# A change to a kernel

A Trainium2 kernel in raw Bass. Each change is traced through the code before it is run; then its result is given, and at the end why.

## The inputs

From the reference program:

~~~python
kernel_name = 'mk_prb_d1_jaxref_r4_00393f'
_drawn_inputs = setup_inputs
def setup_inputs(seed: int=0):
    np.random.seed(seed)
    _w = jnp.asarray
    def _L0_attn_setup():
        import jax, jax.numpy as jnp
        import numpy as np
        NUM_HEADS = 16
        EPS = 1e-05
        key = jax.random.key(seed)
        k1, k2, k3 = jax.random.split(key, 3)
        b, n, d = (2, 512, 256)
        x = jax.random.normal(k1, (b, n, d), dtype=jnp.float32)
        wqkv = jax.random.normal(k2, (d, 3 * d), dtype=jnp.float32) * (1.0 / np.sqrt(d))
        wo = jax.random.normal(k3, (d, d), dtype=jnp.float32) * (1.0 / np.sqrt(d))
        return {'x': x, 'wqkv': wqkv, 'wo': wo}
    _L0_attn_in = _L0_attn_setup()
    def _L0_ffn_setup():
        import jax, jax.numpy as jnp
        import numpy as np
        from jax import lax
        H = 256
        E = 8
        E_MLP = E - 4
        TOP_K = 2
        I = 128
        KC = 4
        SHARED_SCALE = 1.0
        key = jax.random.key(seed)
        ks = jax.random.split(key, 8)
        B, S = (4, 1024)
        s_h = 1.0 / np.sqrt(H)
        s_i = 1.0 / np.sqrt(I)
        return {'hidden_states': jax.random.normal(ks[0], (B, S, H), dtype=jnp.float32), 'Wr': jax.random.normal(ks[1], (H, E), dtype=jnp.float32) * s_h, 'router_bias': jnp.zeros((E,), dtype=jnp.float32), 'Wg': jax.random.normal(ks[2], (E_MLP, H, I), dtype=jnp.float32) * s_h, 'Wu': jax.random.normal(ks[3], (E_MLP, H, I), dtype=jnp.float32) * s_h, 'Wd': jax.random.normal(ks[4], (E_MLP, I, H), dtype=jnp.float32) * s_i, 'conv_w': jax.random.normal(ks[5], (KC, 1, H), dtype=jnp.float32) * (1.0 / np.sqrt(KC)), 'conv_b': jnp.zeros((H,), dtype=jnp.float32)}
    _L0_ffn_in = _L0_ffn_setup()
    _d = {'L0_attn_x': _L0_attn_in['x'], 'L0_attn_wqkv': _L0_attn_in['wqkv'], 'L0_attn_wo': _L0_attn_in['wo'], 'L0_ffn_Wr': _L0_ffn_in['Wr'], 'L0_ffn_router_bias': _L0_ffn_in['router_bias'], 'L0_ffn_Wg': _L0_ffn_in['Wg'], 'L0_ffn_Wu': _L0_ffn_in['Wu'], 'L0_ffn_Wd': _L0_ffn_in['Wd'], 'L0_ffn_conv_w': _L0_ffn_in['conv_w'], 'L0_ffn_conv_b': _L0_ffn_in['conv_b']}
    _x0 = _d['L0_attn_x']
    _d['L0_attn_x'] = jax.random.normal(jax.random.fold_in(jax.random.key(seed), 1), (8, 2048, 256), dtype=_x0.dtype)
    del _x0
    return _d
def setup_inputs(seed=0):
    import zlib
    import numpy as np
    out = dict(_drawn_inputs(seed))
    spreads = {'L0_ffn_router_bias': (0.0, 0.1), 'L0_ffn_conv_b': (0.0, 0.1)}
    factors = {}
    for name, (base, spread) in spreads.items():
        noise = np.random.default_rng([zlib.crc32(name.encode()), seed]).standard_normal(out[name].shape)
        drawn = base * np.exp(spread * noise) if base else spread * noise
        out[name] = jnp.asarray(drawn.astype(out[name].dtype))
    for name, factor in factors.items():
        out[name] = (out[name] * factor).astype(out[name].dtype)
    return out
~~~

## The kernel

This version passes the check below. Parts that the changes do not touch are left out, as marked.

~~~python
from contextlib import ExitStack
import concourse.bass as bass
from concourse import mybir
F32 = mybir.dt.float32
F32R = mybir.dt.float32r
U32 = mybir.dt.uint32
ALU = mybir.AluOpType
ACT = mybir.ActivationFunctionType
AX = mybir.AxisListType
P = 128
def layer_kernel(nc, x, wqkv, wo, w_router, router_bias, w_gate, w_up, w_down, conv_w, conv_b,
                 tables, expert_rows, out):
    n_seq, seq_len, D = x.shape
    E, _, I = w_gate.shape
    NR = w_router.shape[1]
    HD = 16
    C = D // P
    T = 4
    BT = T * P
    BPS = seq_len // BT
    TAPS = conv_w.shape[2]
    HALO = TAPS - 1
    EPS_LN, EPS_DEN, EPS_W = 1e-5, 1e-5, 1e-9
    VW = D + NR
    PAIRS = D // (2 * HD)
    PPG = PAIRS // C
    ROWS = 4
# ... lines 28 to 33 stand in the diff
    cw_rows = nc.dram_tensor("cw_rows", (E * T, P), F32, kind="Internal").ap()
    with ExitStack() as ctx:
        def sb(name, shape, dt=F32):
            return ctx.enter_context(nc.sbuf_tensor(name, shape, dt))
        def bank(name):
            return ctx.enter_context(nc.psum_tensor(name, [P, BT], F32))
        def sem(name):
            return ctx.enter_context(nc.semaphore(name))
        wqk_h, wqk_l = sb("wqk_h", [P, C, 2 * D], F32R), sb("wqk_l", [P, C, 2 * D], F32R)
        wvr_h, wvr_l = sb("wvr_h", [P, C, VW], F32R), sb("wvr_l", [P, C, VW], F32R)
        wgu_h, wgu_l = sb("wgu_h", [P, 2, E, C, I], F32R), sb("wgu_l", [P, 2, E, C, I], F32R)
        wd_h, wd_l = sb("wd_h", [P, E, D], F32R), sb("wd_l", [P, E, D], F32R)
        wo_h, wo_l = sb("wo_h", [P, C, D], F32R), sb("wo_l", [P, C, D], F32R)
# ... lines 47 to 50 left out
        ident_s = tables_s[:, 0:P]
        causal_s = tables_s[:, P:2 * P]
        same_head_s = tables_s[:, 2 * P:3 * P]
        parity_s = tables_s[:, 3 * P:3 * P + 2]
        iota_s = tables_s[:, 3 * P + 2:].rearrange("p (t n) -> p t n", t=T)
        zeros = sb("zeros", [P, 8])
        half = sb("half", [P, T])
        spare = sb("spare", [P, 1])
        x_t = sb("x_t", [P, BPS, T, D])
        xn = sb("xn", [P, T, D])
# ... lines 61 to 65 left out
        xT = sb("xT", [P, 2, C, HALO + BT])
        xh, xl = sb("xh", [P, 2, C, BT], F32R), sb("xl", [P, 2, C, BT], F32R)
        kT = sb("kT", [P, C, BT])
        qT = sb("qT", [P, C, BT])
        qp = sb("qp", [P, C, 2, BT])
        ksum = sb("ksum", [P, C, BT])
        qks = sb("qks", [P, C, BT])
        qks_tok = sb("qks_tok", [P, C, BT])
        den = sb("den", [P, C, NB * HPB])
        dene = sb("dene", [P, C, NB * HPB])
# ... lines 76 to 83 stand in the diff
        scoreb = sb("scoreb", [P, T, NR])
        top = sb("top", [P, T, 8])
        topi = sb("topi", [P, T, 8], U32)
        hot = sb("hot", [P, 2, T, NR])
        picked = sb("picked", [P, T, NR])
        wsum = sb("wsum", [P, 3, T])
        cw = sb("cw", [P, NR, T])
        cwt = sb("cwt", [P, NR * T])
        c46 = sb("c46", [P, T])
        same = sb("same", [P, T, D])
        cwb = sb("cwb", [P, E, BT])
        sg = sb("sg", [P, BT])
        hid = sb("hid", [P, E, BT])
# ... lines 97 to 103 stand in the diff
        st_o = st[:, 14 * D:16 * D].rearrange("p (c n) -> p c n", c=C)
# ... lines 105 to 117 stand in the diff
        expert_in = sem("expert_in")
        out_in = sem("out_in")
        small_in = sem("small_in")
        x_in = [sem(f"x_in{j}") for j in range(BPS)]
        stored = sem("stored")
        cw_out = sem("cw_out")
        cw_in = sem("cw_in")
        w_hi = sem("w_hi")
# ... lines 126 to 131 stand in the diff
        s_xn = sem("s_xn")
        s_xtr = sem("s_xtr")
        s_halo = sem("s_halo")
        s_xT = sem("s_xT")
        s_xh = sem("s_xh")
        s_xl = sem("s_xl")
        s_vp = sem("s_vp")
        s_sig = sem("s_sig")
# ... lines 140 to 147 left out
        s_ktok = sem("s_ktok")
        s_qp = sem("s_qp")
        s_qT = sem("s_qT")
        s_qp2 = sem("s_qp2")
        s_den = sem("s_den")
        s_dene = sem("s_dene")
        s_s = sem("s_s")
        s_sm = sem("s_sm")
        s_num = sem("s_num")
        s_rd = sem("s_rd")
        s_y = sem("s_y")
        s_yh = sem("s_yh")
        s_yl = sem("s_yl")
        s_st = sem("s_st")
        s_bd = sem("s_bd")
# ... lines 163 to 169 stand in the diff
        s_tap0 = sem("s_tap0")
        s_conv = sem("s_conv")
        s_op = sem("s_op")
        s_out = sem("s_out")
        def rounds(engine, body):
            with engine.Fori(0, n_seq - 1) as s:
                for j in range(BPS):
                    body(s, j, BPS)
            for j in range(BPS):
# ... lines 179 to 186 stand in the diff
        SPLITS += [(qkv_in, 3, wvr_h[:, :, D:VW], wvr_l[:, :, D:VW], st_r)]
        SPLITS += [(qkv_in, 3, wqk_h[:, c, :], wqk_l[:, c, :], st_qkv[:, c, 0:2 * D]) for c in range(C)]
        EARLY = len(SPLITS)
        SPLITS += [(expert_in, 4, wgu_h[:, 0], wgu_l[:, 0], st_g), (expert_in, 4, wgu_h[:, 1], wgu_l[:, 1], st_u)]
        SPLITS += [(out_in, 2, wd_h[:, :, :], wd_l[:, :, :], st_d), (out_in, 2, wo_h[:, :, :], wo_l[:, :, :], st_o)]
        N_SPLITS = len(SPLITS)
        OWN_HEADS = 10 + 1 + 2 + 1
        OWN_SETUP = 2 * 2 + OWN_HEADS
# ... lines 195 to 200 stand in the diff
            sp.dma_start(x_t[:, 0], x_v[0]).then_inc(x_in[0], 16)
            sp.dma_start(tables_s[:, :], tables).then_inc(tables_in, 16)
            sp.dma_start(st_r, w_router.rearrange("(c p) n -> p c n", p=P)).then_inc(qkv_in, 16)
            for c in range(C):
                sp.dma_start(st_qkv[:, c, :], wqkv[c * P:(c + 1) * P, :]).then_inc(qkv_in, 16)
            sp.dma_start(conv_ws[:, :, :], conv_w).then_inc(small_in, 16)
            sp.dma_start(conv_bs[:, :], conv_b).then_inc(small_in, 16)
            sp.dma_start(bias_s[:, :], router_bias).then_inc(small_in, 16)
            for src, dst in ((w_gate, st_g), (w_up, st_u)):
                for c in range(C):
                    sp.dma_start(dst[:, :, c, :], src[:, c * P:(c + 1) * P, :].rearrange("e p i -> p e i")
                                 ).then_inc(expert_in, 16)
            sp.dma_start(st_d, w_down.rearrange("e p n -> p e n")).then_inc(out_in, 16)
            sp.dma_start(st_o, wo.rearrange("(c p) n -> p c n", p=P)).then_inc(out_in, 16)
            for j in range(1, BPS):
                sp.dma_start(x_t[:, j], x_v[j]).then_inc(x_in[j], 16)
            def spread_cw(s, j, k):
                sp.wait_ge(s_cw, at(s, j, 1, k + 1))
                for b in range(P // BLK):
                    bs = slice(b * BLK, (b + 1) * BLK)
# ... lines 221 to 227 stand in the diff
                             cw_rows.rearrange("r n -> (r n)").partition_broadcast(P)).then_inc(cw_in, 16)
            def batch(s, j, left):
                b = s * BPS + j
                if left:
                    spread_cw(s, j, 1)
                sp.wait_ge(s_out, at(s, j, T, 2 * T))
                sp.dma_start(out_v[b], x_t[:, j]).then_inc(stored, 16)
                sp.wait_ge(stored, at(s, j, 16, 16))
                if left >= BPS:
                    sp.dma_start(x_t[:, j], x_v[b + BPS]).then_inc(x_in[j], 16)
            spread_cw(0, 0, 0)
            rounds(sp, batch)
        @block.tensor
        def _(pe):
            mm = nc.tensor.matmul
            def product(dst, pairs, first=True, final=True):
                passes = [q for lh, ll, rh, rl in pairs for q in ((lh, rl), (lh, rh), (ll, rh))]
                for n, (lhs, rhs) in enumerate(passes):
                    ins = mm(dst, lhs, rhs, start=first and n == 0, stop=final and n == len(passes) - 1,
                             skip_group_check=not first)
                return ins
# ... lines 249 to 259 stand in the diff
                pe.wait_ge(s_xh, at(s, j, C, k * C + C))
# ... lines 261 to 270 stand in the diff
                    return product(dst, [(wqk_h[:, c, col:col + P], wqk_l[:, c, col:col + P], xh[:, p, c, :],
                                          xl[:, p, c, :]) for c in range(C)])
# ... lines 273 to 280 stand in the diff
                    for t in range(T):
# ... lines 282 to 355 stand in the diff
                        mm(dst[:, c * P:(c + 1) * P], cT[:, c, ts], ident_s[:, :], is_transpose=True,
                           start=c == 0, stop=False, skip_group_check=True)
                    pe.wait_ge(s_yl, at(s, j, T, t + 1))
                    product(dst[:, 0:D], [(yh[:, c, ts], yl[:, c, ts], wo_h[:, c, :], wo_l[:, c, :])
                                          for c in range(C)], first=False, final=False)
                    for e in range(E):
                        if t == 0:
                            pe.wait_ge(s_hl, at(s, j, T, e + 1))
# ... lines 364 to 388 stand in the diff
        def _(act):
            copy = lambda o, i: nc.scalar.activation(o, i, ACT.Copy)
            def high_weights(splits):
# ... lines 392 to 409 stand in the diff
                    copy(vp[:, t, :, 0:3:2, :], VB[t][:, 0:D].rearrange("p (a b d) -> p a b d", a=PAIRS, b=2))
                    act.activation(score[:, t, :], VB[t][:, D:VW], ACT.Sigmoid).then_inc(s_sig, 1)
                for g in range(C):
                    act.wait_ge(s_kp, at(s, j, C, k * C + g + 1))
                    act.activation(kT[:, g, :], KB[g][:, :], ACT.Relu).then_inc(s_kT, 1)
                for g in range(C):
                    act.wait_ge(s_qp, at(s, j, C, k * C + g + 1))
                    act.activation(qT[:, g, :], QB[g][:, :], ACT.Relu).then_inc(s_qT, 1)
                    for par in range(2):
                        ins = act.activation(qp[:, g, par, :], QB[g][:, :], ACT.Relu, scale=parity_s[:, par:par + 1])
                    ins.then_inc(s_qp2, 1)
                for g in range(C):
                    act.wait_ge(s_ktr, at(s, j, C, k * C + g + 1))
                    copy(ktok[:, :, g, :], KTB[g][:, :].rearrange("p (t n) -> p t n", t=T)).then_inc(s_ktok, 1)
                act.wait_ge(s_cw, at(s, j, 1, k + 1))
                for t in range(T):
                    ins = act.activation(same[:, t, :], xn[:, t, :], ACT.Copy, scale=c46[:, t:t + 1])
                ins.then_inc(s_same, 1)
                act.wait_ge(s_same, at(s, j, 1, k + 1))
                for t in range(T):
                    ins = act.activation(xn[:, t, :], xn[:, t, :], ACT.Relu, scale=cw[:, NR - 1, t:t + 1])
                ins.then_inc(s_relu7, 1)
                act.wait_ge(s_den, at(s, j, 1, k + 1))
                act.activation(dene[:, :, :], den[:, :, :], ACT.Copy, bias=EPS_DEN).then_inc(s_dene, 1)
            def batch(s, j, left):
                last = left == 0
# ... lines 436 to 443 stand in the diff
                def high_hid(e):
                    act.wait_ge(s_hid, at(s, j, T, e + 1))
                    copy(hh[:, e, :], hid[:, e, :]).then_inc(s_hh, 1)
                def first_tap():
                    act.wait_ge(s_out, at(s, j, T, T))
                    act.wait_ge(s_halo, at(s, j, 1, 1))
                    for c in range(C):
                        ins = act.activation(cT[:, c, :], xT[:, j % 2, c, 0:BT], ACT.Identity, bias=conv_bs[:, c:c + 1],
                                             scale=conv_ws[:, c, 0:1])
# ... lines 453 to 472 stand in the diff
            heads(0, 0, 0)
            rounds(act, batch)
        @block.gpsimd
        def _(pool):
            pool.memset(zeros[:, :], 0.0).then_inc(set_up, 1)
            pool.memset(half[:, :], -0.5).then_inc(set_up, 1)
            pool.memset(vp[:, :, :, :, :], 0.0).then_inc(set_up, 1)
            def normalise(s, j, k):
# ... lines 481 to 484 left out
                for t in range(T):
                    ins = pool.tensor_scalar(xn[:, t, :], x_t[:, (j + k) % BPS, t, :], negm[:, t:t + 1],
                                             rstd[:, t:t + 1], ALU.add, ALU.mult)
                ins.then_inc(s_xn, 1)
            def low_x(s, j, k, c):
                p = (j + k) % 2
                pool.wait_ge(s_xh, at(s, j, C, k * C + c + 1))
                pool.tensor_tensor(xl[:, p, c, :], xT[:, p, c, HALO:HALO + BT], xh[:, p, c, :].bitcast(F32),
                                   ALU.subtract).then_inc(s_xl, 1)
            def base(s, j, k):
                xb = x_t[:, (j + k) % BPS, :, :]
                pool.wait_ge(s_same, at(s, j, 1, k + 1))
                pool.tensor_tensor(xb, xb, same[:, :, :], ALU.add).then_inc(s_base1, 1)
                pool.wait_ge(s_base1, at(s, j, 1, k + 1))
                pool.wait_ge(s_relu7, at(s, j, 1, k + 1))
                pool.tensor_tensor(xb, xb, xn[:, :, :], ALU.add).then_inc(s_base2, 1)
            def batch(s, j, left):
                last = left == 0
# ... lines 503 to 510 stand in the diff
                                       ALU.subtract).then_inc(s_hl, 1)
                def low_y(t):
# ... lines 513 to 536 stand in the diff
            normalise(0, 0, 0)
# ... lines 538 to 543 stand in the diff
        def _(dve):
            count = {"setup": 0, "body": 0, "in_body": False}
            def own(ins, s, j, apart=False):
                ins.then_inc(s_own, 1)
                if not count["in_body"]:
                    count["setup"] += 1
                    dve.wait_ge(s_own, count["setup"])
                else:
                    count["body"] += 1
                    dve.wait_ge(s_own, s * (BPS * OWN_BODY) + (j * OWN_BODY + count["body"] + OWN_SETUP))
                if apart:
                    dve.memset(spare[:, :], 0.0)
            def statistics(s, j, k):
                b = (j + k) % BPS
# ... lines 558 to 566 left out
                dve.tensor_scalar(negm[:, :], mv[:, :, 0], -1.0, None, ALU.mult)
                dve.tensor_scalar(vare[:, :], mv[:, :, 1], EPS_LN, None, ALU.add).then_inc(s_stats, 1)
            def router(s, j, k):
                dve.wait_ge(s_sig, at(s, j, T, k * T + T))
                bias_b = bias_s[:, :].unsqueeze(1).to_broadcast([P, T, NR])
# ... lines 572 to 578 left out
                own(dve.tensor_tensor(hot[:, :, :, :], iota_s[:, :, :].unsqueeze(1).to_broadcast([P, 2, T, NR]),
                                      topi[:, :, 0:2].rearrange("p t n -> p n t").unsqueeze(3).to_broadcast([P, 2, T, NR]),
                                      ALU.is_equal), s, j)
                own(dve.tensor_tensor(hot[:, 0, :, :], hot[:, 0, :, :], hot[:, 1, :, :], ALU.add), s, j)
                own(dve.tensor_tensor(picked[:, :, :], hot[:, 0, :, :], score[:, :, :], ALU.mult), s, j)
# ... lines 584 to 586 left out
                own(dve.tensor_tensor(cw[:, :, :].rearrange("p r t -> p t r"), picked[:, :, :],
                                      wsum[:, 2, :].unsqueeze(2).to_broadcast([P, T, NR]), ALU.mult), s, j)
                dve.transpose(cwt[:, :], cw[:, :, :].rearrange("p r t -> p (r t)"))
                dve.tensor_tensor(c46[:, :], cw[:, E, :], cw[:, E + 2, :], ALU.add).then_inc(s_cw, 1)
            def key_sums(s, j, k):
                for g in range(C):
                    dve.wait_ge(s_kT, at(s, j, C, k * C + g + 1))
                    before = ksum[:, g, BT - 1:BT] if (j + k) % BPS else 0.0
                    ins = dve.tensor_tensor_scan(ksum[:, g, :], kT[:, g, :], zeros[:, 0:1].to_broadcast([P, BT]),
                                                 before, ALU.add, ALU.add)
                own(ins, s, j)
            def products(s, j, k):
                for g in range(C):
                    dve.wait_ge(s_qT, at(s, j, C, k * C + g + 1))
                    ins = dve.tensor_tensor(qks[:, g, :], qT[:, g, :], ksum[:, g, :], ALU.mult)
                own(ins, s, j)
                for g in range(C):
                    ins = dve.transpose(qks_tok[:, g, :], qks[:, g, :])
                own(ins, s, j)
                for g in range(C):
                    ins = dve.tensor_reduce(den[:, g, :], qks_tok[:, g, :].rearrange("p (b d) -> p b d", d=HD),
                                            AX.X, ALU.add)
                ins.then_inc(s_den, 1)
            def inverses(s, j, k):
                dve.wait_ge(s_dene, at(s, j, 1, k + 1))
                own(dve.reciprocal(rden[:, :, :], dene[:, :, :]), s, j)
# ... lines 613 to 629 stand in the diff
                    else:
                        dve.wait_ge(s_conv, at(s, j, HALO, n - 1))
                    for c in range(C):
                        ins = dve.scalar_tensor_tensor(out=cT[:, c, :], in0=xT[:, j % 2, c, n:n + BT],
                                                       scalar=conv_ws[:, c, n:n + 1], in1=cT[:, c, :],
# ... lines 635 to 676 stand in the diff
                    dve.tensor_tensor(xb, OB[t][:, 0:D], xb, ALU.add).then_inc(s_out, 1)
                if left > 1:
                    assert count["body"] == OWN_BODY, count
            def low_weights(first, stop):
                for n in range(first, stop):
                    _, _, hi, lo, src = SPLITS[n]
                    dve.wait_ge(w_hi, n + 1)
                    dve.tensor_tensor(lo, src, hi.bitcast(F32), ALU.subtract).then_inc(w_split, 1)
            statistics(0, 0, 0)
            statistics(0, 0, 1)
            for n in range(T):
                dve.memset(den[:, 0, n:n + 1], 0.0).then_inc(s_out, 1)
# ... lines 689 to 699 stand in the diff
        "L0_ffn_Wd", "L0_ffn_conv_w", "L0_ffn_conv_b"]
def _constants():
    import numpy as np
    f = np.float32
    p = np.arange(128)
# ... lines 705 to 708 left out
    rows = np.zeros((8, 4, 128), f)
    for e in range(4):
        rows[e, e] = rows[4 + e, e] = 1.0
    iota = np.broadcast_to(np.tile(np.arange(8, dtype=f), 4), (128, 32))
    return {"tables": np.concatenate([ident, causal, same_head, parity, iota], 1), "expert_rows": rows}
# ... lines 714 to 734 left out
~~~

## The check

Each version is built for the chip and then run in the instruction-level simulator with its race detector on. The run must end, and the outputs must be finite and agree with the reference within bounds. A version can fail by a data race, a semaphore race, a deadlock, NaN or inf, wrong values, a read of memory that it has not written, or a refusal by the build. The simulator fills memory that was never written with NaN and refuses most reads of bytes that still belong to an earlier tile.

## Change 1, to the kernel above

~~~diff
--- before.py
+++ after.py
@@ -28,6 +28,9 @@
     BLK = 32
     NB = BT // BLK
     HPB = BLK // HD
+    HALF = P // 2
+    U = T // 2
+    CHUNKS = 2 * T * BPS
     assert I == P and E == T and D == C * P and PPG == ROWS and BPS == 4
     x_v = x.rearrange("s (b t p) c -> (s b) p t c", p=P, t=T)
     out_v = out.rearrange("s (b t p) c -> (s b) p t c", p=P, t=T)
@@ -76,8 +79,9 @@
         rden = sb("rden", [P, C, NB * HPB])
         vp = sb("vp", [P, T, PAIRS, 3, HD])
         ktok = sb("ktok", [P, T, C, P])
-        sm = sb("sm", [P, 2, 2 * PAIRS, P])
-        state_bd = sb("state_bd", [P, D])
+        causal2_s = sb("causal2_s", [P, HALF])
+        sm = sb("sm", [P, U, 2, 2 * PAIRS, HALF])
+        state_bd = sb("state_bd", [P, 4, D])
         yT = sb("yT", [P, 2, C, P])
         yh, yl = sb("yh", [P, C, BT], F32R), sb("yl", [P, C, BT], F32R)
         score = sb("score", [P, T, NR])
@@ -97,7 +101,7 @@
         hh, hl = sb("hh", [P, E, BT], F32R), sb("hl", [P, E, BT], F32R)
         cT = sb("cT", [P, C, BT])
         rdT = qks
-        st = sm[:, :, :, :].rearrange("p a h n -> p (a h n)")
+        st = sm[:, :, :, :, :].rearrange("p u a h n -> p (u a h n)")
         st_qkv = st[:, 0:C * 3 * D].rearrange("p (c n) -> p c n", c=C)
         st_g = st[:, 6 * D:10 * D].rearrange("p (e c i) -> p e c i", e=E, c=C)
         st_u = st[:, 10 * D:14 * D].rearrange("p (e c i) -> p e c i", e=E, c=C)
@@ -105,13 +109,18 @@
         st_d = cwb[:, 0:2, :].rearrange("p c n -> p (c n)").rearrange("p (e n) -> p e n", e=E)
         st_r = cwb[:, 2, 0:C * NR].rearrange("p (c n) -> p c n", c=C)
         SB = [bank(f"scores{f}") for f in range(ROWS)]
-        GB, UB, NUM_, ST_ = bank("gate"), bank("up"), bank("num"), bank("state_sum")
-        NUM = NUM_[:, 0:D]
+        ring = ctx.enter_context(nc.psum_tensor("ring", [P, 3, BT], F32))
+        R = [ring[:, 0, :], ring[:, 2, :]]
+        MID = ring[:, 1, :]
+        ST_ = bank("state_sum")
         ST = ST_[:, 0:C * BLK].rearrange("p (g n) -> p g n", g=C)
-        XB = GB
+        GB = [R[0], R[1]]
+        UB = [R[1], R[0]]
+        NB2 = [(R[0], MID), (MID, R[1])]
+        XB = SB[0:2]
         KB, QB = SB[0:2], SB[2:4]
-        VB = [GB, UB, SB[3], NUM_]
-        OB = [GB, UB, NUM_, GB]
+        VB = [SB[2], SB[3], R[0], R[1]]
+        OB = [MID, R[0], R[1], MID]
         KTB = SB[0:2]
         tables_in = sem("tables_in")
         qkv_in = sem("qkv_in")
@@ -126,6 +135,7 @@
         w_split = sem("w_split")
         set_up = sem("set_up")
         s_own = sem("s_own")
+        s_met = sem("s_met")
         s_bn = sem("s_bn")
         s_stats = sem("s_stats")
         s_rstd = sem("s_rstd")
@@ -163,7 +173,7 @@
         s_gp = sem("s_gp")
         s_sg = sem("s_sg")
         s_up = sem("s_up")
-        s_sgw = sem("s_sgw")
+        s_gu = sem("s_gu")
         s_hid = sem("s_hid")
         s_hh = sem("s_hh")
         s_hl = sem("s_hl")
@@ -179,8 +189,8 @@
                 body(n_seq - 1, j, BPS - 1 - j)
         def at(s, j, per, n):
             return s * (BPS * per) + (j * per + n)
-        def blocks_at(s, j, t):
-            return s * (BPS * T - 1) + (j * T + t)
+        def chunk_at(s, j, n):
+            return s * (CHUNKS - 1) + (2 * T * j + n if j < BPS else CHUNKS - 1 + n)
         def load_at(s, jk):
             return s * 16 + (jk // BPS + 1) * 16
         SPLITS = [(qkv_in, 3, wvr_h[:, :, 0:D], wvr_l[:, :, 0:D], st_qkv[:, :, 2 * D:3 * D])]
@@ -195,6 +205,8 @@
         OWN_BODY = 2 + OWN_HEADS
         def settled(engine):
             engine.wait_ge(set_up, 3)
+        def met(engine):
+            engine.sem_inc(s_met, 1)
         block = ctx.enter_context(nc.Block())
         @block.sync
         def _(sp):
@@ -221,7 +233,7 @@
                     sp.dma_start(cw_rows[:, bs], cwt[b * BLK:b * BLK + E * T, :]).then_inc(cw_out, 16)
                 sp.wait_ge(cw_out, at(s, j, 16 * P // BLK, (k + 1) * 16 * P // BLK))
                 if k:
-                    sp.wait_ge(s_sgw, at(s, j, T, T))
+                    sp.wait_ge(s_hid, at(s, j, T, T))
                 else:
                     sp.wait_ge(w_split, N_SPLITS)
                 sp.dma_start(cwb[:, :, :].rearrange("p e n -> p (e n)"),
@@ -249,11 +261,9 @@
             def turn_xn(s, j, k, c):
                 pe.wait_ge(s_xn, at(s, j, 1, k + 1))
                 if k:
-                    pe.wait_ge(s_sg, at(s, j, T, c + 2))
-                elif c:
-                    pe.wait_ge(s_xT, at(s, j, C, c))
-                for t in range(T):
-                    ins = nc.tensor.transpose(XB[:, t * P:(t + 1) * P], xn[:, t, c * P:(c + 1) * P], ident_s[:, :])
+                    pe.wait_ge(s_sm, at(s, j, U * ROWS, U * ROWS))
+                for t in range(T):
+                    ins = nc.tensor.transpose(XB[c][:, t * P:(t + 1) * P], xn[:, t, c * P:(c + 1) * P], ident_s[:, :])
                 ins.then_inc(s_xtr, 1)
             def heads(s, j, k):
                 p = (j + k) % 2
@@ -261,10 +271,8 @@
                 pe.wait_ge(s_xl, at(s, j, C, k * C + C))
                 for t in range(T):
                     ts = slice(t * P, (t + 1) * P)
-                    if k and t != 2:
-                        pe.wait_ge((s_sg, s_hid, None, s_y)[t], at(s, j, T, T))
-                    elif t == 0:
-                        pe.wait_ge(s_xT, at(s, j, C, C))
+                    if k and t >= 2:
+                        pe.wait_ge((s_gu, s_y)[t - 2], at(s, j, T, T))
                     product(VB[t][:, 0:VW], [(xh[:, p, c, ts], xl[:, p, c, ts], wvr_h[:, c, :], wvr_l[:, c, :])
                                              for c in range(C)]).then_inc(s_vp, 1)
                 def project(dst, col):
@@ -273,8 +281,7 @@
                 for g in range(C):
                     project(KB[g][:, :], D + g * P).then_inc(s_kp, 1)
                 for g in range(C):
-                    if g:
-                        pe.wait_ge(s_sig, at(s, j, T, k * T + 3))
+                    pe.wait_ge(s_sig, at(s, j, T, k * T + g + 1))
                     project(QB[g][:, :], g * P).then_inc(s_qp, 1)
                 for g in range(C):
                     pe.wait_ge(s_kT, at(s, j, C, k * C + g + 1))
@@ -282,74 +289,90 @@
                         ins = nc.tensor.transpose(KTB[g][:, t * P:(t + 1) * P], kT[:, g, t * P:(t + 1) * P],
                                                   ident_s[:, :])
                     ins.then_inc(s_ktr, 1)
+            def scores(s, j, k, u):
+                if u:
+                    pe.wait_ge(s_sm, at(s, j, U * ROWS, ROWS))
+                else:
+                    pe.wait_ge(s_qp2, at(s, j, C, k * C + C))
+                    pe.wait_ge(s_ktok, at(s, j, C, k * C + C))
+                for tt in range(2):
+                    for g in range(C):
+                        at_ = (tt * C + g) * P
+                        for h in range(2):
+                            n0 = (2 * u + tt) * P + h * HALF
+                            for f in range(ROWS):
+                                rows = slice(BLK * f, BLK * f + BLK)
+                                ins = mm(SB[f][h * HALF:(h + 1) * HALF, at_:at_ + P], kT[rows, g, n0:n0 + HALF],
+                                         qp[rows, g, :, n0:n0 + HALF], start=True, stop=True)
+                ins.then_inc(s_s, 1)
+            def state_sum(s, j, k, n):
+                first = (j + k) % BPS == 0 and n == 0
+                if not first:
+                    pe.wait_ge(s_bd, chunk_at(s, j + k, n))
+                    met(pe)
+                t, h = n // 2, n % 2
+                toks = slice(h * HALF, (h + 1) * HALF)
+                for g in range(C):
+                    for m in range(PPG):
+                        rows = slice(BLK * m, BLK * m + BLK)
+                        ins = mm(ST[rows, g, :], ktok[toks, t, g, rows], vp[toks, t, g * PPG + m, 0:3:2, :],
+                                 start=first and g == 0, stop=True, skip_group_check=True)
+                ins.then_inc(s_st, 1)
             def batch(s, j, left):
                 last = left == 0
                 p = j % 2
-                def scores(t):
-                    if t:
-                        pe.wait_ge(s_sm, at(s, j, T * ROWS, ROWS * t))
-                    else:
-                        pe.wait_ge(s_qp2, at(s, j, C, C))
-                        pe.wait_ge(s_ktok, at(s, j, C, C))
-                    ts = slice(t * P, (t + 1) * P)
-                    for g in range(C):
-                        for f in range(ROWS):
-                            rows = slice(BLK * f, BLK * f + BLK)
-                            ins = mm(SB[f][:, g * 2 * P:(g + 1) * 2 * P], kT[rows, g, ts], qp[rows, g, :, ts],
-                                     start=g == 0, stop=True, skip_group_check=g > 0)
-                    ins.then_inc(s_s, 1)
                 def gate_up(t):
                     for u in range(2):
-                        if u == 0 and t == 0:
-                            pe.wait_ge(s_out, at(s, j, T, T))
-                        elif u == 0:
-                            pe.wait_ge(s_sg, at(s, j, T, t))
-                            if not last and t > 1:
-                                pe.wait_ge(s_xT, at(s, j, C, C + t - 1))
-                        elif t:
-                            pe.wait_ge(s_hid, at(s, j, T, t))
-                        product((GB, UB)[u][:, :], [(wgu_h[:, u, t, c, :], wgu_l[:, u, t, c, :], xh[:, p, c, :],
+                        if t == 0:
+                            pe.wait_ge(s_out, at(s, j, T, 2 + u))
+                        else:
+                            pe.wait_ge((s_gu, s_y)[u], at(s, j, T, t))
+                        product((GB, UB)[u][t % 2], [(wgu_h[:, u, t, c, :], wgu_l[:, u, t, c, :], xh[:, p, c, :],
                                                      xl[:, p, c, :]) for c in range(C)]
                                 ).then_inc((s_gp, s_up)[u], 1)
                 def numerators(t):
-                    ts = slice(t * P, (t + 1) * P)
                     first_tile = j == 0 and t == 0
-                    if t:
-                        pe.wait_ge(s_y, at(s, j, T, t))
-                    else:
-                        pe.wait_ge(s_out, at(s, j, T, 3))
-                    if not first_tile:
-                        pe.wait_ge(s_bd, blocks_at(s, j, t))
-                        for g in range(C):
-                            gs = slice(g * P, (g + 1) * P)
-                            mm(NUM[:, gs], state_bd[:, gs], qT[:, g, ts], start=g == 0, stop=False,
-                               skip_group_check=True)
+                    if t == 0:
+                        pe.wait_ge(s_out, at(s, j, T, T))
+                    pe.wait_ge(s_sg, at(s, j, T, t + 1))
+                    met(pe)
+                    if j < BPS - 1 or t < T - 1:
+                        state_sum(s, j, 0, 2 * t + 1)
+                    if t % 2 == 0:
+                        pe.wait_ge(s_sm, at(s, j, U * ROWS, ROWS * (t // 2 + 1)))
+                        met(pe)
                     for g in range(C):
-                        for m in range(PPG):
-                            rows = slice(BLK * m, BLK * m + BLK)
-                            ins = mm(ST[rows, g, :], ktok[:, t, g, rows], vp[:, t, g * PPG + m, 0:3:2, :],
-                                     start=first_tile and g == 0, stop=True, skip_group_check=True)
-                    ins.then_inc(s_st, 1)
-                    pe.wait_ge(s_sm, at(s, j, T * ROWS, ROWS * t + ROWS))
-                    for g in range(C):
-                        gs = slice(g * P, (g + 1) * P)
+                        gs = slice(g * HALF, (g + 1) * HALF)
                         for par in range(2):
                             for m in range(PPG):
                                 pair = g * PPG + m
-                                window = vp[:, t, pair, par:par + 2, :].rearrange("p a d -> p (a d)")
-                                ins = mm(NUM[32 * m:32 * m + 32, gs], window, sm[:, t % 2, 2 * pair + par, :],
-                                         start=first_tile and par == 0 and g == 0, stop=par == 1,
-                                         skip_group_check=True)
+                                for h in range(2):
+                                    toks = slice(h * HALF, (h + 1) * HALF)
+                                    window = vp[toks, t, pair, par:par + 2, :].rearrange("p a d -> p (a d)")
+                                    mm(NB2[t % 2][h][BLK * m:BLK * m + BLK, gs], window,
+                                       sm[toks, t // 2, t % 2, 2 * pair + par, :], start=par == 0 and g == 0,
+                                       stop=False, skip_group_check=True)
+                    for h in range(2):
+                        if first_tile and h == 0:
+                            continue
+                        n = 2 * t + h
+                        pe.wait_ge(s_bd, chunk_at(s, j, n))
+                        for g in range(C):
+                            n0 = t * P + h * HALF
+                            ins = mm(NB2[t % 2][h][:, g * HALF:(g + 1) * HALF], state_bd[:, n % 4, g * P:(g + 1) * P],
+                                     qT[:, g, n0:n0 + HALF], start=False, stop=True, skip_group_check=True)
                     ins.then_inc(s_num, 1)
+                    if t < T - 1:
+                        state_sum(s, j, 0, 2 * t + 2)
                 def output(t):
                     ts = slice(t * P, (t + 1) * P)
                     dst = OB[t]
                     if t == 3:
                         pe.wait_ge(s_out, at(s, j, T, T + 1))
-                    elif not last:
-                        pe.wait_ge(s_sig, at(s, j, T, T + (1, 2, 4)[t]))
+                    elif t == 0 or last:
+                        pe.wait_ge((s_y, s_gu, s_y)[t], at(s, j, T, T))
                     else:
-                        pe.wait_ge((s_sg, s_hid, s_y)[t], at(s, j, T, T))
+                        pe.wait_ge(s_sig, at(s, j, T, T + 2 + t))
                     if t == 0:
                         pe.wait_ge(s_conv, at(s, j, HALO, HALO))
                     for c in range(C):
@@ -364,25 +387,28 @@
                         ins = product(dst[:, 0:D], [(hh[:, e, ts], hl[:, e, ts], wd_h[:, e, :], wd_l[:, e, :])],
                                       first=False, final=e == E - 1)
                     ins.then_inc(s_op, 1)
-                scores(0)
-                gate_up(0)
-                for t in range(T):
-                    if t < T - 1:
-                        scores(t + 1)
-                    if not last and t in (1, 2):
-                        turn_xn(s, j, 1, t - 1)
+                for t in range(T):
+                    gate_up(t)
                     numerators(t)
-                    if t < T - 1:
-                        gate_up(t + 1)
+                    if t == 0:
+                        scores(s, j, 0, 1)
+                    if t == 1 and not last:
+                        for c in range(C):
+                            turn_xn(s, j, 1, c)
                 if not last:
                     heads(s, j, 1)
                 for t in range(T):
+                    if t == T - 1 and not last:
+                        scores(s, j, 1, 0)
+                        state_sum(s, j, 1, 0)
                     output(t)
             pe.wait_ge(tables_in, 16)
             for c in range(C):
                 turn_xn(0, 0, 0, c)
             pe.wait_ge(w_split, EARLY)
             heads(0, 0, 0)
+            scores(0, 0, 0, 0)
+            state_sum(0, 0, 0, 0)
             pe.wait_ge(w_split, N_SPLITS)
             rounds(pe, batch)
         @block.scalar
@@ -392,18 +418,21 @@
                 for loaded, n, hi, _, src in splits:
                     act.wait_ge(loaded, 16 * n)
                     copy(hi, src).then_inc(w_hi, 1)
-            def fill_xT(s, j, k, c):
+            def fill_xT(s, j, k):
                 p = (j + k) % 2
-                if c == 0:
-                    if (j + k) % BPS:
-                        act.activation(xT[:, p, :, 0:HALO], xT[:, 1 - p, :, BT:BT + HALO], ACT.Copy).then_inc(s_halo, 1)
-                    else:
-                        act.activation(xT[:, p, :, 0:HALO], zeros[:, 0:C * HALO].rearrange("p (c h) -> p c h", c=C),
-                                       ACT.Copy).then_inc(s_halo, 1)
-                act.wait_ge(s_xtr, at(s, j, C, k * C + c + 1))
-                copy(xT[:, p, c, HALO:HALO + BT], XB[:, :]).then_inc(s_xT, 1)
-                act.wait_ge(s_xT, at(s, j, C, k * C + c + 1))
-                copy(xh[:, p, c, :], xT[:, p, c, HALO:HALO + BT]).then_inc(s_xh, 1)
+                if (j + k) % BPS:
+                    act.activation(xT[:, p, :, 0:HALO], xT[:, 1 - p, :, BT:BT + HALO], ACT.Copy).then_inc(s_halo, 1)
+                else:
+                    act.activation(xT[:, p, :, 0:HALO], zeros[:, 0:C * HALO].rearrange("p (c h) -> p c h", c=C),
+                                   ACT.Copy).then_inc(s_halo, 1)
+                for c in range(C):
+                    act.wait_ge(s_xtr, at(s, j, C, k * C + c + 1))
+                    copy(xT[:, p, c, HALO:HALO + BT], XB[c][:, :]).then_inc(s_xT, 1)
+            def high_x(s, j, k):
+                p = (j + k) % 2
+                for c in range(C):
+                    act.wait_ge(s_xT, at(s, j, C, k * C + c + 1))
+                    copy(xh[:, p, c, :], xT[:, p, c, HALO:HALO + BT]).then_inc(s_xh, 1)
             def heads(s, j, k):
                 for t in range(T):
                     act.wait_ge(s_vp, at(s, j, T, k * T + t + 1))
@@ -436,8 +465,8 @@
                 def silu(t):
                     act.wait_ge(s_gp, at(s, j, T, t + 1))
                     if t:
-                        act.wait_ge(s_hid, at(s, j, T, t))
-                    act.activation(sg[:, :], GB[:, :], ACT.Silu).then_inc(s_sg, 1)
+                        act.wait_ge(s_gu, at(s, j, T, t))
+                    act.activation(sg[:, :], GB[t % 2], ACT.Silu).then_inc(s_sg, 1)
                 def high_y(t):
                     act.wait_ge(s_y, at(s, j, T, t + 1))
                     copy(yh[:, :, t * P:(t + 1) * P], yT[:, t % 2, :, :]).then_inc(s_yh, 1)
@@ -453,20 +482,27 @@
                     ins.then_inc(s_tap0, 1)
                 silu(0)
                 first_tap()
+                high_y(0)
+                silu(1)
                 high_hid(0)
-                for t in range(1, T):
-                    if not last and t > 1:
-                        fill_xT(s, j, 1, t - 2)
-                    silu(t)
-                    high_y(t - 1)
-                    high_hid(t)
-                high_y(T - 1)
+                high_y(1)
+                if not last:
+                    fill_xT(s, j, 1)
+                silu(2)
+                if not last:
+                    high_x(s, j, 1)
+                high_hid(1)
+                high_y(2)
+                silu(3)
+                high_hid(2)
+                high_y(3)
+                high_hid(3)
                 if not last:
                     heads(s, j, 1)
             high_weights(SPLITS[:EARLY])
             act.wait_ge(set_up, 3)
-            for c in range(C):
-                fill_xT(0, 0, 0, c)
+            fill_xT(0, 0, 0)
+            high_x(0, 0, 0)
             high_weights(SPLITS[EARLY:])
             act.wait_ge(small_in, 16 * 3)
             act.wait_ge(tables_in, 16)
@@ -503,8 +539,8 @@
                 def weigh(e):
                     if e == 0:
                         pool.wait_ge(cw_in, at(s, j, 16, 16))
-                    pool.wait_ge(s_sg, at(s, j, T, e + 1))
-                    pool.tensor_tensor(sg[:, :], sg[:, :], cwb[:, e, :], ALU.mult).then_inc(s_sgw, 1)
+                    pool.wait_ge(s_gu, at(s, j, T, e + 1))
+                    pool.tensor_tensor(hid[:, e, :], hid[:, e, :], cwb[:, e, :], ALU.mult).then_inc(s_hid, 1)
                 def low_hid(e):
                     pool.wait_ge(s_hh, at(s, j, T, e + 1))
                     pool.tensor_tensor(hl[:, e, :], hid[:, e, :], hh[:, e, :].bitcast(F32),
@@ -513,24 +549,23 @@
                     pool.wait_ge(s_yh, at(s, j, T, t + 1))
                     pool.tensor_tensor(yl[:, :, t * P:(t + 1) * P], yT[:, t % 2, :, :],
                                        yh[:, :, t * P:(t + 1) * P].bitcast(F32), ALU.subtract).then_inc(s_yl, 1)
-                weigh(0)
                 if not last:
                     normalise(s, j, 1)
+                weigh(0)
+                low_y(0)
                 weigh(1)
                 low_hid(0)
-                low_y(0)
+                low_y(1)
                 if not last:
-                    low_x(s, j, 1, 0)
+                    for c in range(C):
+                        low_x(s, j, 1, c)
                 weigh(2)
                 low_hid(1)
-                low_y(1)
-                if not last:
-                    low_x(s, j, 1, 1)
+                low_y(2)
                 weigh(3)
                 low_hid(2)
-                low_y(2)
+                low_y(3)
                 low_hid(3)
-                low_y(3)
                 if not last:
                     base(s, j, 1)
             pool.wait_ge(set_up, 3)
@@ -538,6 +573,10 @@
             for c in range(C):
                 low_x(0, 0, 0, c)
             pool.wait_ge(tables_in, 16)
+            for h in range(2):
+                rows = slice(h * HALF, (h + 1) * HALF)
+                pool.tensor_tensor(causal2_s[rows, :], causal_s[rows, rows], causal_s[rows, rows],
+                                   ALU.mult).then_inc(set_up, 1)
             base(0, 0, 0)
             rounds(pool, batch)
         @block.vector
@@ -613,17 +652,22 @@
                 for g in range(C):
                     dve.transpose(rdT[:, g, :].rearrange("p (b d) -> p b d", d=HD),
                                   rden[:, g, :].unsqueeze(2).to_broadcast([P, NB * HPB, HD])).then_inc(s_rd, 1)
+            def mask(s, j, k, u):
+                dve.wait_ge(s_s, at(s, j, U, k * U + u + 1))
+                for f in range(ROWS):
+                    heads = sm[:, u, :, :, :].rearrange("p t (g m a) n -> p (t g) m a n", g=C, a=2)[:, :, f, :, :]
+                    dve.tensor_tensor(heads, SB[f][:, :].rearrange("p (t a n) -> p t a n", a=2, n=HALF),
+                                      causal2_s[:, :].unsqueeze(1).unsqueeze(1).to_broadcast([P, 2 * C, 2, HALF]),
+                                      ALU.mult).then_inc(s_sm, 1)
+            def blocks(s, j, k, n):
+                dve.wait_ge(s_st, chunk_at(s, j + k, n))
+                dve.tensor_tensor(state_bd[:, n % 4, :].rearrange("p (g m n) -> p g m n", g=C, m=PPG),
+                                  ST.unsqueeze(2).to_broadcast([P, C, PPG, BLK]),
+                                  same_head_s[:, :].rearrange("p (m n) -> p m n", m=PPG).unsqueeze(1)
+                                  .to_broadcast([P, C, PPG, BLK]), ALU.mult).then_inc(s_bd, 1)
             def batch(s, j, left):
                 last = left == 0
                 count["body"], count["in_body"] = 0, True
-                def mask(t):
-                    dve.wait_ge(s_s, at(s, j, T, t + 1))
-                    for f in range(ROWS):
-                        heads = sm[:, t % 2, :, :].rearrange("p (g m a) n -> p g m (a n)", g=C, a=2)[:, :, f, :]
-                        dve.tensor_tensor(heads.rearrange("p g (a n) -> p g a n", a=2),
-                                          SB[f][:, :].rearrange("p (g a n) -> p g a n", g=C, a=2),
-                                          causal_s[:, :].unsqueeze(1).unsqueeze(1).to_broadcast([P, C, 2, P]),
-                                          ALU.mult).then_inc(s_sm, 1)
                 def tap(n):
                     if n == 1:
                         dve.wait_ge(s_tap0, at(s, j, 1, 1))
@@ -635,42 +679,45 @@
                                                        op0=ALU.mult, op1=ALU.add)
                     ins.then_inc(s_conv, 1)
                 def gate_up(t):
-                    dve.wait_ge(s_sgw, at(s, j, T, t + 1))
+                    dve.wait_ge(s_sg, at(s, j, T, t + 1))
                     dve.wait_ge(s_up, at(s, j, T, t + 1))
-                    dve.tensor_tensor(hid[:, t, :], UB[:, :], sg[:, :], ALU.mult).then_inc(s_hid, 1)
+                    dve.tensor_tensor(hid[:, t, :], UB[t % 2], sg[:, :], ALU.mult).then_inc(s_gu, 1)
                 def attend(t):
-                    if j < BPS - 1 or t < T - 1:
-                        dve.wait_ge(s_st, at(s, j, T, t + 1))
-                        dve.tensor_tensor(state_bd[:, :].rearrange("p (g m n) -> p g m n", g=C, m=PPG),
-                                          ST.unsqueeze(2).to_broadcast([P, C, PPG, BLK]),
-                                          same_head_s[:, :].rearrange("p (m n) -> p m n", m=PPG).unsqueeze(1)
-                                          .to_broadcast([P, C, PPG, BLK]), ALU.mult).then_inc(s_bd, 1)
+                    if t < T - 1:
+                        blocks(s, j, 0, 2 * t + 2)
+                    elif j < BPS - 1:
+                        blocks(s, j, 1, 0)
                     dve.wait_ge(s_num, at(s, j, T, t + 1))
                     if t > 1:
                         dve.wait_ge(s_yl, at(s, j, T, t - 1))
                     if t == 0:
                         dve.wait_ge(s_rd, at(s, j, C, C))
-                    dve.tensor_tensor(yT[:, t % 2, :, :], NUM.rearrange("p (g n) -> p g n", g=C),
-                                      rdT[:, :, t * P:(t + 1) * P], ALU.mult).then_inc(s_y, 1)
-                mask(0)
-                gate_up(0)
-                for t in range(T):
+                    r = t % 2
+                    dve.tensor_tensor(yT[:, t % 2, :, :].rearrange("p g (h n) -> p g h n", h=2),
+                                      ring[:, r:r + 2, 0:P].rearrange("p h (g n) -> p g h n", g=C),
+                                      rdT[:, :, t * P:(t + 1) * P].rearrange("p g (h n) -> p g h n", h=2),
+                                      ALU.mult).then_inc(s_y, 1)
                     if t < T - 1:
-                        mask(t + 1)
+                        blocks(s, j, 0, 2 * t + 3)
+                for t in range(T):
+                    gate_up(t)
                     attend(t)
-                    if t < T - 1:
-                        tap(t + 1)
-                        gate_up(t + 1)
+                    if t == 0:
+                        mask(s, j, 0, 1)
+                    else:
+                        tap(t)
                 if left > 1:
                     statistics(s, j, 2)
                 if not last:
                     router(s, j, 1)
                     key_sums(s, j, 1)
-                for t in range(T):
-                    if t == 1 and not last:
-                        products(s, j, 1)
+                    products(s, j, 1)
+                for t in range(T):
+                    if t == 2 and not last:
+                        inverses(s, j, 1)
                     if t == 3 and not last:
-                        inverses(s, j, 1)
+                        mask(s, j, 1, 0)
+                        blocks(s, j, 1, 1)
                     dve.wait_ge(s_base2, at(s, j, 1, 1))
                     dve.wait_ge(s_op, at(s, j, T, t + 1))
                     xb = x_t[:, j, t, :]
@@ -689,11 +736,13 @@
             low_weights(0, N_SPLITS)
             dve.wait_ge(small_in, 16 * 3)
             dve.wait_ge(tables_in, 16)
-            dve.wait_ge(set_up, 3)
+            dve.wait_ge(set_up, 5)
             router(0, 0, 0)
             key_sums(0, 0, 0)
             products(0, 0, 0)
             inverses(0, 0, 0)
+            mask(0, 0, 0, 0)
+            blocks(0, 0, 0, 1)
             assert count["setup"] == OWN_SETUP, count
             rounds(dve, batch)
 _INS = ["L0_attn_x", "L0_attn_wqkv", "L0_attn_wo", "L0_ffn_Wr", "L0_ffn_router_bias", "L0_ffn_Wg", "L0_ffn_Wu",
~~~

### Trace

1. Hunks, in order.
- Constants: `HALF`=64, `U`=2, `CHUNKS`=32.
- `causal2_s` is new; `sm` becomes [P,2,2,16,64], still 4096 elements; `state_bd` gets 4 slots; the `st` view follows.
- PSUM: `ring` of 3 banks, R0, MID, R1. GB=[R0,R1], UB=[R1,R0], NB2=[(R0,MID),(MID,R1)], XB=SB0,SB1, VB=[SB2,SB3,R0,R1], OB=[MID,R0,R1,MID].
- Semaphores: `s_met` new, `s_sgw` replaced by `s_gu`; `chunk_at` replaces `blocks_at`; `met` calls `sem_inc`.
- SP: `spread_cw` waits on `s_hid`.
- PE: new waits in `turn_xn`, `heads`, `output`; `scores`, `state_sum`, `numerators` work on 64-token chunks.
- ACT: `fill_xT` and `high_x` split, batch reordered.
- Pool: `weigh` scales `hid`; `causal2_s` is built.
- DVE: `mask` and `blocks` hoisted, `attend` reads two ring banks, batch and setup reordered.

2. Space. PSUM holds 4+3+1 = 8 banks. SBUF grows by 3072+256 bytes per partition; the total cannot be formed because lines 47-50 and 61-65 are left out.

3. Does a wait on `set_up` become ambiguous? Pool increments three times, waits `set_up>=3` itself, then adds two for `causal2_s`. Values 3 and 5 each name one prefix of Pool's stream. `mask` reads `causal2_s` behind `dve.wait_ge(set_up, 5)`. Each half has both inputs and the output on the same partitions. Closed.

4. Chunk counts. `chunk_at(0,0,n)`=n. PE setup `state_sum(0)` gives `s_st`=1; DVE `blocks(0,0,0,1)` waits for 1, writes slot 1, `s_bd`=1. `numerators(0)`: `state_sum(1)` waits `s_bd>=1`, `s_st`=2; h=1 reads slot 1; then `state_sum(2)` waits `s_bd>=2`. DVE `attend(0)` starts with `blocks(2)` (`s_st>=2`), waits `s_num`, ends with `blocks(3)` (`s_st>=3`). No cycle.
At t=3, j=0: `state_sum(7)` gives 8; `blocks(s,0,1,0)` waits `chunk_at(0,1,0)`=8 and writes slot 0. `state_sum(s,0,1,0)` waits `s_bd>=8`, gives 9; `blocks(s,0,1,1)` waits 9.
At j=3, chunk 7 is skipped, so `s_st`=`s_bd`=31. The next sequence's first sum gives 32; `chunk_at(0,4,1)`=32=`chunk_at(1,0,1)`. The counts agree.

5. Is ST overwritten while DVE reads it? Each non-first `state_sum` waits for the `s_bd` of the preceding `blocks`. The first sum of a sequence has no wait, but `numerators(3)` at j=3, h=1 waited `s_bd>=31`, the last read. Closed. For `state_bd`, slot n%4 was last read for chunk n-4; the `s_st` increment DVE waits on comes from a later matmul, and the Trainium skill, TensorE: Matmul & The Clock Gate, states that matmuls complete in program order.

6. Row tiles into one bank. `scores`: row tile f goes to bank SB[f]; h picks the column tile. Numerators: row half h goes to `NB2[..][h]`, two different banks. `state_sum` alternates row halves 0-63 and 64-127 into the ST bank, but each sum waits on `s_bd`, which follows the completion of the one before. following 128-row `state_bd` matmul accumulates into R0/MID (MID/R1 for odd t) after 64-row matmuls; `pe.wait_ge(s_bd, ...)` in front of it was raised from an earlier `s_st`, so it gives no completion wait on those matmuls. The Trainium skill, PSUM — Partial Sum Buffer, names the collision for row tiles of one tiling mode; across modes the Trainium skill does not say. This stays open as a risk.

7. Written-bits. `scores` uses `start=True` per matmul on disjoint columns or partition halves with no accumulation: correct. Numerators start at par=0, g=0 for each quadrant m and bank h; g=1, par=0 finds cleared bits and overwrites; par=1 and the state matmul add. ST's first sum covers all four quadrants at g=0. In `output`, `start=c == 0` opens the bank.

8. Ring banks in the t loop.
- gate(0) into R0 waits `s_out>=T+...`: `at(s,j,T,2)` with the 4 setup increments means the previous batch's output 1 (OB[1]=R0). up(0) into R1 waits for output 2. MID waits for output 3 in `numerators(0)`. In batch 0, VB[2], VB[3] were read before `s_sig` 3, 4; PE waited `s_qp2`, which ACT raises later. Closed.
- `numerators(0)` writes R0 after `s_sg>=1`. gate(1) writes R1 after `s_gu>=1`. up(1) writes R0 after `s_y>=1`, which also frees MID for `numerators(1)`; R1 is freed by `s_sg>=2`.
- gate(2) writes R0 after `s_gu>=2` (up(1) read); up(2) writes R1 after `s_y>=2`. The t=3 trip mirrors t=1.
- `attend(0)` reads R0,MID while PE writes R1; `attend(1)` reads MID,R1 while gate(2) writes R0. ACT `silu(1)` reads R1 before `numerators(1)`. No shared bank.
- VB[2]=R0 waits `s_gu>=4`; VB[3]=R1 waits `s_y>=4`. `output(0)` MID waits `s_y`; `output(1)`, `output(2)` wait `s_sig` T+3, T+4; `output(3)` waits output 0 read.

9. SB banks. `scores(u=1)` waits `s_sm>=4`. `turn_xn` waits `s_sm>=8`, which also covers VB[0], VB[1]. KB reuses SB0/SB1 after `s_xh>=C`, which follows the XB reads. QB[g] waits `s_sig` g+1. `scores(k=1,u=0)` waits `s_qp2`, `s_ktok`. All closed. ACT `heads` overwrites `kT`, `qT`, `vp`, `ktok` behind PE increments that follow all numerators.

10. `sm` aliases `st`. Setup `mask` writes `sm` after DVE `low_weights`, its last reader, and after further waits on its own semaphore. Later `mask(u=1)` overwrites bytes read by the previous batch's numerators 2,3, behind `s_s` from later matmuls.

11. SBUF neighbours.
- `hid[:, t]`: DVE writes after `s_up`; the previous readers (`high_hid`, `low_hid`) precede `s_hl`, which the previous `output(0)` waited. Pool scales after `s_gu`; ACT reads after `s_hid`.
- `sg`: `silu(t)` waits `s_gu>=t`; `silu(0)` follows `s_gp`, behind the previous batch's `s_gu` wait.
- `yT` slot: `s_yl` t-1 covers both readers.
- `products` writes `qks`=`rdT` after `attend(3)` read it on DVE; `router`'s own waits lie between. `inverses` overwrites `qks` behind `s_dene`.
- `xh[1-p]`, `xT[1-p]`: `high_x` follows `s_xtr`, after the previous batch's matmuls; the halo copy follows `first_tap`'s wait on `s_out`, after the previous taps.
- Pool `normalise` now leads the batch and writes `xn` directly after `base` read it on Pool (setup and batch end alike). Formerly `weigh(0)` stood between. Lines 481-484 hold its waits and are left out, so this cannot be settled.
- `cT`: `tap(3)` precedes `s_conv>=3`.

12. Deadlock at the batch tail? PE `output(0..2)` needs `s_y`, `s_sig` (in the last batch `s_gu` and `s_y` instead), `s_conv`, `s_yl`, `s_hl`, none of which depends on DVE's output loop. DVE t=2 `inverses` needs `s_dene`, which needs `s_cw`, `s_den`, both raised earlier. DVE t=3 `mask` needs `scores`, issued before `output(3)`. `state_sum(k=1,0)` needs `s_bd` from `attend(3)`. `numerators(2)` needs `s_sm>=8` from the mask after `attend(0)`. SP's `s_hid>=4` precedes the `cwb` overwrite; `cw_in` is needed only next batch. No cycle. `s_met` is never waited on.

13. No printed line shows a fault that is certain. The open risks, ranked: the 128-row state matmul following 64-row matmuls in one bank (step 6), the `xn` write in `normalise` (step 11), then SBUF room. The riskiest access that can be settled is `state_sum` alternating row halves into ST, closed by `pe.wait_ge(s_bd, chunk_at(s, j + k, n))`. The forecast is a pass.

Verdict before the run: it passes the check (chance of passing: 62 in 100).

### Result

The version failed with a data race.

~~~text
RaceCondition: Serialization hazard (Pool instruction with Q7 core 4 reading SBUF partitions 64-79 then Pool instruction with Q7 core 0 reading SBUF partitions 64-79): the earlier instruction is Pool instruction #15 and engine Pool is only synchronized with Pool instructions through #13 when the current instruction issues; two Q7 cores both reading, or both writing, the same 16 SBUF partitions at the same time can corrupt data and hang the Pool engine (seen on trn2 hardware). Make the Pool engine wait for the earlier instruction's completion before it issues the current one.
Earlier instruction:
I-5441 :  PL TensorTensor wait:S[s_xh]>=2 out=[dt.float32r@xl_set+512:[[2048, 128], [1, 512]]] in=[dt.float32@xT_set+518:[[2060, 128], [1, 512]], dt.float32@xh_set+512:[[2048, 128], [1, 512]]] op=AluOpType.subtract  update:S[s_xl]++1
Current instruction:
I-5444 :  PL TensorTensor out=[dt.float32@causal2_s_set+4096:[[64, 64], [1, 64]]] in=[dt.float32@tables_s_set+26944:[[418, 64], [1, 64]], dt.float32@tables_s_set+26944:[[418, 64], [1, 64]]] op=AluOpType.mult  update:S[set_up]++1
~~~

## Trying a fix

The message sets `low_x(0, 0, 0, 1)` (#15, I-5441, `xl_set+512`, partitions 0-127) against the h=1 product into `causal2_s` (I-5444, 64 partitions; 26944 = 64*418 + 192). Pool cores count from an operand's start partition, so partitions 64-79 belong to core 4 in the first and to core 0 in the second. The new loop waits only on `tables_in`, raised by a DMA, so nothing proves #15 complete; Pool is known done through #13. Needed is Pool's own completion wait in front of the loop: the two setup `low_x` calls raise `s_xl` to C = 2. The h=0 product starts at partition 0 and matches. Behind h=1, `base` starts at 0 again, but its `s_same` wait follows `s_cw`, which follows DVE's `set_up` wait for 5. Other printed Pool operands start at 0.

~~~diff
--- before.py
+++ after.py
@@ -574,4 +574,5 @@
                 low_x(0, 0, 0, c)
             pool.wait_ge(tables_in, 16)
+            pool.wait_ge(s_xl, C)
             for h in range(2):
                 rows = slice(h * HALF, (h + 1) * HALF)
~~~

`s_xl` at 2 proves both `low_x` instructions complete before either half of `causal2_s` issues, so core 0 cannot meet core 4. No later `s_xl` increment precedes the wait, and `low_x` needs nothing from the loop, so neither an ambiguous count nor a deadlock arises. No space is added. The weight left is on faults hidden so far: the 128-row state matmul behind 64-row ones in one bank, and the left-out waits of `normalise`. Chance of passing: 70 in 100.

The patched version passed the check.

The run confirms that the race is gone and that the check finds no second fault; the patched version was not run on a chip. The patch cures the fault and leaves the change whole. It also holds back the h=0 product, which starts at partition 0 and does not need the wait, so its overlap with `low_x` is given up. The same wait inside the loop, for h=1 only, would keep that overlap.

## Why change 1 failed

The rule that decides the case is the message's: two Q7 cores must not both read, or both write, the same 16 partitions at once, even in different tensors. The Trainium skill, GPSIMD Engine Reference, says that consecutive Pool instructions are no barrier between cores. Before the change every printed Pool operand spanned 128 partitions, so each core kept to its own 16. The message reports corruption and hangs on trn2 hardware.

The trace in hindsight. Step 3 went wrong. It closed the new instructions with "Each half has both inputs and the output on the same partitions. Closed." That tested operand alignment and the `set_up` values, and never visited the Pool neighbours: `low_x` before, `base` after. The code showed the first printed Pool operand that starts at partition 64, from `rows = slice(h * HALF, (h + 1) * HALF)`, with only a DMA wait after `low_x`. Step 13 carried the miss on: its "No printed line shows a fault that is certain" and its ranked risks leave out the Pool build, whose lines are printed.

Step 8 wrote "`s_out>=T+...`", which is not the wait of batch 0; the wait is `at(s, j, T, 2 + u)`, met in batch 0 by the 4 setup increments alone. From batch 1 on it means the previous batch's output 1 for u=0, as the step says. Step 6 wrote "each sum waits on `s_bd`", but the first sum of a sequence does not, as step 5 says; it uses the same row half as the sum before it, so its conclusion stands.

The lines behind the risks of steps 6 and 11 are unchanged in the patched version; the simulator raised neither, which for the risk of step 6 settles nothing for the chip. The SBUF room is settled, since the patched version has the same allocations and was built.

To carry over. When a change adds a Pool instruction, compare its start partition with those of the Pool instructions before and after it. Where the starts differ and two cores would both read, or both write, the same partitions, check that Pool waits for the completion of the earlier instruction before it issues the later one, whichever tensors they use.
